# A change to a kernel

A Trainium2 kernel in Tile. Each change is traced through the code before it is run; then its result is given, and at the end why.

## The reference

~~~python
import numpy as np
import jax
import jax.numpy as jnp
def _softmax(x, axis=-1):
    return jax.nn.softmax(x, axis=axis)
def _gelu(x):
    return jax.nn.gelu(x, approximate=True)
def _silu(x):
    return jax.nn.silu(x)
def _sigmoid(x):
    return jax.nn.sigmoid(x)
def _layernorm(x, axis=-1, eps=1e-05):
    m = jnp.mean(x, axis=axis, keepdims=True)
    v = jnp.var(x, axis=axis, keepdims=True)
    return (x - m) / jnp.sqrt(v + eps)
def _scatter_add(tgt, idx, src, axis=0):
    return tgt.at[idx].add(src)
def _segment_sum(src, seg, n):
    return jax.ops.segment_sum(src, seg, n)
kernel_name = 'mk_gnn_resnorm_d2_gnn_r8_8b49ae'
def setup_inputs(seed: int=0):
    np.random.seed(seed)
    _w = jnp.asarray
    def _rec_inputs():
        import jax
        import jax.numpy as jnp
        _gk = jax.random.key(seed)
        x = -0.000202 + 1 * jax.random.normal(jax.random.fold_in(_gk, 1), (12500, 64), jnp.float32)
        src = jax.random.randint(jax.random.fold_in(_gk, 2), (400000,), 0, 12500, jnp.int32)
        dst = jnp.minimum((12500 * jax.random.uniform(jax.random.fold_in(_gk, 3), (400000,)) ** 2.0).astype(jnp.int32), 99999)
        _o = jnp.argsort(dst, stable=True)
        src = src[_o]
        dst = dst[_o]
        edge_attr_32 = -8.62073e-06 + 0.999901 * jax.random.normal(jax.random.fold_in(_gk, 11), (400000, 32), jnp.float32)
        return (x, src, dst, edge_attr_32)
    x, src, dst, edge_attr_32 = _rec_inputs()
    def _L0_gnn_setup():
        import jax, jax.numpy as jnp
        import numpy as np
        N_NODES = 12500
        N_EDGES = 125000
        NODE_DIM = 64
        EDGE_DIM = 32
        EPS = 1e-05
        SLOPE = 0.1
        def _mlp2(v, W1, b1, W2, b2):
            h = jax.nn.leaky_relu(v @ W1 + b1, negative_slope=SLOPE)
            return h @ W2 + b2
        key = jax.random.key(seed)
        ks = jax.random.split(key, 8)
        s = 0.05
        return {'x': jax.random.normal(ks[0], (N_NODES, NODE_DIM), dtype=jnp.float32), 'edge_attr': jax.random.normal(ks[1], (N_EDGES, EDGE_DIM), dtype=jnp.float32), 'W1n': jax.random.normal(ks[2], (NODE_DIM, 2 * NODE_DIM), dtype=jnp.float32) * s, 'b1n': jnp.zeros((2 * NODE_DIM,), dtype=jnp.float32), 'W2n': jax.random.normal(ks[3], (2 * NODE_DIM, NODE_DIM), dtype=jnp.float32) * s, 'b2n': jnp.zeros((NODE_DIM,), dtype=jnp.float32), 'W1e': jax.random.normal(ks[4], (EDGE_DIM, NODE_DIM), dtype=jnp.float32) * s, 'b1e': jnp.zeros((NODE_DIM,), dtype=jnp.float32), 'W2e': jax.random.normal(ks[5], (NODE_DIM, NODE_DIM), dtype=jnp.float32) * s, 'b2e': jnp.zeros((NODE_DIM,), dtype=jnp.float32), 'res_w': jnp.ones((1,), dtype=jnp.float32), 'dp_scale': jnp.ones((1,), dtype=jnp.float32), 'gamma': jnp.ones((NODE_DIM,), dtype=jnp.float32), 'beta': jnp.zeros((NODE_DIM,), dtype=jnp.float32), 'edge_index': jax.random.randint(ks[6], (2, N_EDGES), 0, N_NODES, dtype=jnp.int64) if jax.config.jax_enable_x64 else jax.random.randint(ks[6], (2, N_EDGES), 0, N_NODES, dtype=jnp.int32)}
    _L0_gnn_all = _L0_gnn_setup()
    _L0_gnn_in = {k: v for k, v in _L0_gnn_all.items() if k in ('W1n', 'b1n', 'W2n', 'b2n', 'W1e', 'b1e', 'W2e', 'b2e', 'res_w', 'dp_scale', 'gamma', 'beta')}
    del _L0_gnn_all
    def _L1_gnn_setup():
        import jax, jax.numpy as jnp
        import numpy as np
        N = 8192
        E = 131072
        K = 2
        key = jax.random.key(seed)
        k1, k2, k3, k4 = jax.random.split(key, 4)
        x = jax.random.normal(k1, (N, 64), dtype=jnp.float32)
        edge_index = jax.random.randint(k2, (2, E), 0, N, dtype=jnp.int64)
        W = jax.random.normal(k3, (64, 64), dtype=jnp.float32) * (1.0 / np.sqrt(64))
        b = jax.random.normal(k4, (64,), dtype=jnp.float32) * 0.01
        return {'x': x, 'edge_index': edge_index, 'W': W, 'b': b}
    _L1_gnn_all = _L1_gnn_setup()
    _L1_gnn_in = {k: v for k, v in _L1_gnn_all.items() if k in ('W', 'b')}
    del _L1_gnn_all
    return {'x': x, 'src': src, 'dst': dst, 'edge_attr_32': edge_attr_32, 'L0_gnn_W1n': _L0_gnn_in['W1n'], 'L0_gnn_b1n': _L0_gnn_in['b1n'], 'L0_gnn_W2n': _L0_gnn_in['W2n'], 'L0_gnn_b2n': _L0_gnn_in['b2n'], 'L0_gnn_W1e': _L0_gnn_in['W1e'], 'L0_gnn_b1e': _L0_gnn_in['b1e'], 'L0_gnn_W2e': _L0_gnn_in['W2e'], 'L0_gnn_b2e': _L0_gnn_in['b2e'], 'L0_gnn_res_w': _L0_gnn_in['res_w'], 'L0_gnn_dp_scale': _L0_gnn_in['dp_scale'], 'L0_gnn_gamma': _L0_gnn_in['gamma'], 'L0_gnn_beta': _L0_gnn_in['beta'], 'L1_gnn_W': _L1_gnn_in['W'], 'L1_gnn_b': _L1_gnn_in['b']}
def reference(x, src, dst, edge_attr_32, L0_gnn_W1n, L0_gnn_b1n, L0_gnn_W2n, L0_gnn_b2n, L0_gnn_W1e, L0_gnn_b1e, L0_gnn_W2e, L0_gnn_b2e, L0_gnn_res_w, L0_gnn_dp_scale, L0_gnn_gamma, L0_gnn_beta, L1_gnn_W, L1_gnn_b):
    import jax
    import jax.numpy as jnp
    def _L0_gnn_ref(x, edge_attr, W1n, b1n, W2n, b2n, W1e, b1e, W2e, b2e, res_w, dp_scale, gamma, beta, edge_index):
        import jax, jax.numpy as jnp
        import numpy as np
        N_NODES = 12500
        N_EDGES = 125000
        NODE_DIM = 64
        EDGE_DIM = 32
        EPS = 1e-05
        SLOPE = 0.1
        def _mlp2(v, W1, b1, W2, b2):
            h = jax.nn.leaky_relu(v @ W1 + b1, negative_slope=SLOPE)
            return h @ W2 + b2
        num_nodes = x.shape[0]
        x_t = _mlp2(x, W1n, b1n, W2n, b2n)
        e_t = _mlp2(edge_attr, W1e, b1e, W2e, b2e)
        src, dst = (edge_index[0], edge_index[1])
        msgs = x_t[src] * e_t * dp_scale
        aggregated = jax.ops.segment_sum(msgs, dst, num_segments=num_nodes)
        out = x + aggregated * res_w
        mu = jnp.mean(out, axis=-1, keepdims=True)
        var = jnp.mean(jnp.square(out - mu), axis=-1, keepdims=True)
        return (out - mu) * jax.lax.rsqrt(var + EPS) * gamma + beta
    def _L1_gnn_ref(x, edge_index, W, b):
        import jax, jax.numpy as jnp
        import numpy as np
        N = 8192
        E = 131072
        K = 2
        n = x.shape[0]
        loops = jnp.arange(n, dtype=edge_index.dtype)
        row = jnp.concatenate([edge_index[0], loops])
        col = jnp.concatenate([edge_index[1], loops])
        deg = jax.ops.segment_sum(jnp.ones_like(col, dtype=x.dtype), col, num_segments=n)
        deg_inv_sqrt = jnp.where(deg > 0, jax.lax.rsqrt(jnp.maximum(deg, 1e-12)), 0.0).astype(x.dtype)
        edge_weight = deg_inv_sqrt[row] * deg_inv_sqrt[col]
        h = x
        for _ in range(K):
            msgs = edge_weight[:, None] * h[col]
            h = jax.ops.segment_sum(msgs, row, num_segments=n)
        out = h @ W.T + b
        return out
    edge_index = jnp.stack([src, dst])
    x = _layernorm(x + _L0_gnn_ref(x, edge_attr_32, L0_gnn_W1n, L0_gnn_b1n, L0_gnn_W2n, L0_gnn_b2n, L0_gnn_W1e, L0_gnn_b1e, L0_gnn_W2e, L0_gnn_b2e, L0_gnn_res_w, L0_gnn_dp_scale, L0_gnn_gamma, L0_gnn_beta, edge_index), axis=-1)
    x = _layernorm(x + _L1_gnn_ref(x, edge_index, L1_gnn_W, L1_gnn_b), axis=-1)
    return x
_drawn_inputs = setup_inputs
def setup_inputs(seed=0):
    import zlib
    import numpy as np
    out = dict(_drawn_inputs(seed))
    spreads = {'L0_gnn_b1n': (0.0, 0.1),
     'L0_gnn_b2n': (0.0, 0.1),
     'L0_gnn_b1e': (0.0, 0.1),
     'L0_gnn_b2e': (0.0, 0.1),
     'L0_gnn_gamma': (1.0, 0.2),
     'L0_gnn_beta': (0.0, 0.1)}
    factors = {'L1_gnn_b': 4.86}
    for name, (base, spread) in spreads.items():
        noise = np.random.default_rng([zlib.crc32(name.encode()), seed]).standard_normal(out[name].shape)
        drawn = base * np.exp(spread * noise) if base else spread * noise
        out[name] = jnp.asarray(drawn.astype(out[name].dtype))
    for name, factor in factors.items():
        out[name] = (out[name] * factor).astype(out[name].dtype)
    return out
~~~

## The kernel

This version passes the check below. Parts that the changes do not touch are left out, as marked.

~~~python
import math
from contextlib import ExitStack
import numpy as np
import concourse.bass as bass
import concourse.tile as tile
from concourse import mybir
from concourse.bass import ds
from concourse.masks import make_identity
from concourse._compat import with_exitstack
F32 = mybir.dt.float32
BF16 = mybir.dt.bfloat16
FP8 = mybir.dt.float8e4
I16 = mybir.dt.int16
I32 = mybir.dt.int32
AF = mybir.ActivationFunctionType
ALU = mybir.AluOpType
AX = mybir.AxisListType
PSUM = bass.MemoryType.PSUM
P = 128
N = 12500
E = 400000
D = 64
ED = 32
H = 2 * D
EPS = 1e-5
SLOPE = 0.1
MAGIC = 12582912.0
SCC = 3
QC = 4 * SCC
NCH = E // P
NQ = -(-NCH // QC)
EPAD = NQ * QC * P
SEGQ = 16
NSEG = -(-NQ // SEGQ)
SEGC = SEGQ * QC
REL = 32
PAD_DST = 30000
NW = -(-N // P)
NPAD = NW * P
LASTK = N - (NW - 1) * P
RING = 7
LNW = 4
FA = 32
FB = 391
PITCH = FA * FB
NBLK = N // 4
Z = 5.5
ER = 128
NRUN = E // ER
NCAND = 36
EXT = 130
STG = 8
MAXDUP = 16
NBIG = 48
SC = 512
NSC = -(-PITCH // SC)
def _share(n):
    return math.sqrt(n / N)
def _plan_slots():
    cost = {1: 249, 2: 267, 4: 302}
    blocks = []
    for k in range(NBLK):
        best = None
        for w in (1, 2, 4):
            caps = []
            for g in range(4 // w):
                n = 4 * k + g * w
                p = _share(n + w) - _share(n)
                m = E * p
                caps.append(math.ceil((m + Z * math.sqrt(m * (1 - p))) / P))
            c = cost[w] * sum(caps)
            if best is None or c < best[0]:
                best = (c, w, caps)
        blocks.append(best)
    return blocks
def _plan_windows():
    res = []
    for q in range(NQ):
        lo_e, hi_e = q * QC * P, min((q + 1) * QC * P, E)
        def node(e, s):
            p = e / E
            p = min(max(p + s * 6.0 * math.sqrt(max(p * (1 - p), 0.0) / E), 0.0), 1.0)
            return min(N * p * p + s * 0.5, N - 1)
        res.append((int(max(node(lo_e, -1), 0) // P), int(node(hi_e, 1) // P)))
    return res
BLOCKS = _plan_slots()
QWIN = _plan_windows()
SGS = []
_hi = NW
for _n in (14, 14, 14, 14, 14, 12, 8, 4, 3, 1):
    SGS.append((_hi - _n, _hi))
# ... lines 92 to 98 stand in the diff
HT = 4
TROWS = NPAD + P
def _slot_tables():
    slots = []
    for k in range(NBLK - 1, -1, -1):
        _, w, caps = BLOCKS[k]
        for g in range(4 // w):
            for j in range(caps[g]):
                slots.append((k, w, g, j, j == caps[g] - 1))
    return slots
SLOTS = _slot_tables()
NSB = -(-len(SLOTS) // P)
SB4 = 4
NSBP = -(-NSB // SB4) * SB4
def _first_run(n):
    p = _share(n)
    e = E * p - 6.5 * math.sqrt(E * p * (1 - p)) - 2
    return min(max(int(e // ER), 0), NRUN - NCAND)
def slot_runs():
    r = np.zeros((NSBP * P,), np.int64)
    for i, (k, w, g, _, _) in enumerate(SLOTS):
        r[i] = _first_run(4 * k + g * w)
    return r.reshape(NSBP, P).T[:, :, None] + np.arange(NCAND)
def shape_tables():
    t = np.full((NSBP * P,), 20000.0, np.float32)
    j = np.zeros((NSBP * P,), np.float32)
    e = np.zeros((NSBP * P,), np.float32)
    for i, (k, w, g, jj, last) in enumerate(SLOTS):
        base = 4 * k + g * w
        t[i] = base
        j[i] = P * jj
        e[i] = base + w if last else 0.0
    tabs = [np.ascontiguousarray(v.reshape(NSBP, P).T) for v in (t, j, e)]
    first = slot_runs()[:, :, 0]
    used = tabs[0] < N
    tabs.append((first - 1).astype(np.float32))
    tabs.append(np.where(used & (first > 0), 0.5, -1.0).astype(np.float32))
    tabs.append(
        np.where(used & (first < NRUN - NCAND), NCAND - 0.5, NCAND + 1.0).astype(
            np.float32
        )
    )
    lo = np.array([[P * a for a, _ in QWIN]], np.float32)
    hi = np.array([[P * (b + 1) - 1 for _, b in QWIN]], np.float32)
    return tabs + [lo, hi]
@with_exitstack
def tile_fast(
    ctx: ExitStack,
    tc: tile.TileContext,
    flag: bass.AP,
    xpad: bass.AP,
    xT: bass.AP,
    srcs: bass.AP,
    dsts: bass.AP,
    dstn: bass.AP,
    base: bass.AP,
    base4: bass.AP,
    qlo: bass.AP,
    qhi: bass.AP,
    runs: bass.AP,
    cand: bass.AP,
    edges: bass.AP,
    slotT: bass.AP,
    slotJ: bass.AP,
    slotE: bass.AP,
    slotR: bass.AP,
    slotLo: bass.AP,
    slotHi: bass.AP,
    winlo: bass.AP,
    winhi: bass.AP,
    srcrow: bass.AP,
    ea: bass.AP,
    W1n: bass.AP,
    b1n: bass.AP,
    W2n: bass.AP,
    b2n: bass.AP,
    W1e: bass.AP,
    b1e: bass.AP,
    W2e: bass.AP,
    b2e: bass.AP,
# ... lines 179 to 186 left out
):
    nc = tc.nc
    xt_tab = tc.dram_tile([NPAD, D], F32, name="xt_tab")
    x1_tab = tc.dram_tile([P, NW, D], F32, name="x1_tab")
# ... lines 191 to 194 left out
    hop_tab = [tc.dram_tile([TROWS, D], F32, name=f"hop_tab{t}") for t in range(HT)]
# ... lines 196 to 198 left out
    keep = ctx.enter_context(tc.tile_pool(name="keep", bufs=1))
    gp = keep.tile([P, NW, 3, D], BF16, name="gp")
    hacc = keep.tile([P, NW, D], F32, name="hacc")
    dis = keep.tile([P, NW], F32, name="dis")
# ... lines 203 to 216 left out
    with tc.tile_pool(name="srch", bufs=2) as srch, tc.tile_pool(
        name="srch1", bufs=1
    ) as srch1, tc.tile_pool(name="ps0", bufs=4, space=PSUM) as ps0:
# ... lines 220 to 234 left out
        XC = 7 * P
# ... lines 236 to 249 left out
        with tc.high_priority():
            nc.vector.tensor_tensor(
                lt, cd, sT[:, :, None].to_broadcast([P, NSBP, NCAND]), op=ALU.is_lt
# ... lines 253 to 264 left out
        for c in range(0, NPAD // 2, XC):
            for h in range(2):
# ... lines 267 to 283 left out
                po = ps0.tile([P, XC // P, D], F32, name="po0")
                for i in range(XC // P):
                    nc.tensor.matmul(
                        po[:, i, :],
# ... lines 288 to 293 left out
                mlp_done = nc.vector.tensor_add(
                    xt, po, b2nt[:, None, :].to_broadcast([P, XC // P, D])
# ... lines 296 to 307 left out
        for k in range(0, NSBP, SB4):
            ks = slice(k, k + SB4)
            lt2 = srch.tile([P, SB4, ER], F32, name="lt2")
            nc.vector.tensor_tensor(
                lt2,
                run[:, ks, :],
                sT[:, ks, None].to_broadcast([P, SB4, ER]),
# ... lines 315 to 337 left out
        nc.vector.tensor_copy(iota_k, iota_f[:, :P, None].to_broadcast([P, P, KS]))
# ... lines 339 to 348 left out
        with tc.tile_pool(name="tmp0", bufs=1) as t0:
# ... lines 350 to 372 left out
        with tc.tile_pool(name="tmp1", bufs=1) as t1:
            r = t1.tile([1, D], F32, name="b2r")
            nc.sync.dma_start(r, b2e[None, :])
            for k in range(3):
# ... lines 377 to 383 left out
                nc.vector.tensor_copy(hw, h[:, None, :].to_broadcast([1, 2 * SCC, D]))
# ... lines 385 to 400 left out
        d2 = const.tile([P, NW], F32, name="d2")
# ... lines 402 to 428 left out
    lnp = main.enter_context(tc.tile_pool(name="lnp", bufs=1))
# ... lines 430 to 450 left out
    def load_seg(k):
# ... lines 452 to 460 left out
        nc.vector.tensor_tensor(
            rel.rearrange("p (s c) -> p s c", c=SCC),
            di.rearrange("p (s c) -> p s c", c=SCC),
            bs[:, :, None].to_broadcast([P, SEGQ * 4, SCC]),
# ... lines 465 to 534 left out
    def level1(q):
        def f():
# ... lines 537 to 539 left out
            nc.vector.tensor_tensor(
                oh,
                iota_f[:, None, :REL].to_broadcast([P, QC, REL]),
                rel[:, c0 : c0 + QC, None].to_broadcast([P, QC, REL]),
# ... lines 544 to 561 left out
    def level2(q):
        def f():
# ... lines 564 to 574 left out
            tot = tots.pop(q)
# ... lines 576 to 585 left out
    def layernorm(y, v, k):
# ... lines 587 to 589 left out
        nc.vector.tensor_sub(y, v, m[:, :k, None].to_broadcast([P, k, D]))
# ... lines 591 to 597 left out
        nc.vector.tensor_mul(y, y, r[:, :k, None].to_broadcast([P, k, D]))
# ... lines 599 to 605 left out
    def nodes(lo, hi):
        k = hi - lo
        ws = slice(lo, hi)
        acc = lnp.tile([P, LNW, D + 1], F32, name="accw", bufs=2)
        i = 0
        while i < k:
# ... lines 612 to 627 left out
        nc.vector.tensor_mul(y, y, gam[:, None, :].to_broadcast([P, k, D]))
        nc.vector.tensor_add(y, y, bet[:, None, :].to_broadcast([P, k, D]))
        nc.vector.tensor_add(y, y, xs)
        x1 = lnp.tile([P, LNW, D], F32, name="x1", bufs=2)[:, :k]
        layernorm(x1, y, k)
        deg = lnp.tile([P, LNW], F32, name="deg")
        nc.scalar.activation(deg[:, :k], acc[:, :, D], AF.Sqrt, bias=1.0)
        nc.vector.reciprocal(dis[:, ws], deg[:, :k])
        nc.vector.tensor_mul(d2[:, ws], dis[:, ws], dis[:, ws])
        g = lnp.tile([P, LNW, D], F32, name="lg")[:, :k]
        nc.vector.tensor_mul(g, x1, dis[:, ws, None].to_broadcast([P, k, D]))
        nc.vector.tensor_add(hacc[:, ws, :], hacc[:, ws, :], g)
        split3(g, ws, k)
        nc.vector.tensor_add(x1, x1, bb[:, None, :].to_broadcast([P, k, D]))
        nc.sync.dma_start(x1_tab[:, ws, :], x1)
# ... lines 643 to 655 left out
    def prepare(k4):
        ed = eds.pop(k4)
        src = ed[:, :, :P, 0]
        dst = ed[:, :, :P, 1]
        ks = slice(k4 * SB4, (k4 + 1) * SB4)
# ... lines 661 to 664 left out
        nc.vector.tensor_tensor(
            key, dst, sT[:, ks, None].to_broadcast([P, SB4, P]), op=ALU.subtract
# ... lines 667 to 693 left out
    def key_onehot(i):
        w = SLOTS[i][1]
        j0, n = i % P, 1
        while n < KS and i + n < len(SLOTS) and j0 + n < P and SLOTS[i + n][1] == w:
# ... lines 698 to 700 left out
        nc.vector.tensor_tensor(
            t[:, : w * FA, :n],
            iota_k[:, : w * FA, :n],
            keyT[:, None, j0 : j0 + n].to_broadcast([P, w * FA, n]),
# ... lines 705 to 713 left out
    def adjacency():
        i = 0
        stage = None
        for k in range(NBLK - 1, -1, -1):
# ... lines 718 to 726 left out
            for g in range(4 // w):
                rows = slice(g * w * FA, (g + 1) * w * FA)
                for j in range(caps[g]):
# ... lines 730 to 741 left out
                    nc.tensor.matmul(
                        pa[rows, :],
                        koh.pop(i),
# ... lines 745 to 747 left out
                        tile_position=(0, rows.start),
# ... lines 749 to 791 left out
    def scatter_start(pool, psum, psum1):
        tri = pool.tile([P, P, QC], BF16, name="tri")
        nc.vector.tensor_scalar(
            tri,
            iota_f[:, :P, None].to_broadcast([P, P, QC]),
# ... lines 797 to 820 left out
    def scatter_seg(k):
# ... lines 822 to 829 left out
        nc.vector.tensor_tensor(
            w.rearrange("p (s c) -> p s c", c=SCC),
            di.rearrange("p (s c) -> p s c", c=SCC),
            bs[:, :, None].to_broadcast([P, SEGQ * 4, SCC]),
# ... lines 834 to 836 left out
        nc.vector.tensor_tensor(
            key,
            w.rearrange("p (q c) -> p q c", c=QC),
            spc["kofs"][:, None, :].to_broadcast([P, SEGQ, QC]),
# ... lines 841 to 850 left out
        nc.vector.scalar_tensor_tensor(row, si, float(NW), w, op0=ALU.mult, op1=ALU.add)
        spc["segs"][k] = [t.rearrange("p (q c) -> p q c", c=QC) for t in (sn, row)]
        spc["segs"][k].append(key)
    def scatter_prep(q, ct, first):
# ... lines 855 to 863 left out
        nc.vector.tensor_tensor(
            sel, row, sn[:, None, :].to_broadcast([P, P, QC]), op=ALU.is_equal
# ... lines 866 to 877 left out
        nc.vector.tensor_tensor(
            oh,
            iota_k[:, :, :QC],
            key[:, None, :].to_broadcast([P, P, QC]),
# ... lines 882 to 896 left out
    def load_adj(pool, sg, c):
        lo, hi = SGS[sg]
        w = min(SC, PITCH - c * SC)
        t = pool.tile([P, SGMAX, SC], FP8, name="at")
        full = (min(hi * P, N) - lo * P) // P
        nc.sync.dma_start(
            t[:, :full, :w],
            adj[sg][: full * P, c * SC : c * SC + w].rearrange("(w p) s -> p w s", p=P),
        )
        if full < hi - lo:
            nc.sync.dma_start(
                t[:LASTK, full, :w], adj[sg][full * P :, c * SC : c * SC + w]
            )
        return t
    def hop_mms(acc, t, lo, hi, c, first):
        w = min(SC, PITCH - c * SC)
        mms = []
        n = hi - lo
        def hm(i, start):
            kk = LASTK if lo + i == NW - 1 else P
# ... lines 917 to 924 left out
        def lw(i):
            kk = LASTK if lo + i == NW - 1 else P
# ... lines 927 to 944 left out
    def hop1():
        pend = []
        for sg in range(len(SGS)):
            while not (
# ... lines 949 to 955 left out
            for c in range(NSC):
                if c + 2 < NSC:
                    tiles[c + 2] = load_adj(hopp, sg, c + 2)
                acc = psH.tile([P, SC], F32, name="hacc_p")
                w = min(SC, PITCH - c * SC)
                for f in hop_mms(acc, tiles.pop(c), *SGS[sg], c, True):
                    f()
                    yield 240
                ev = hevp.tile([P, SC], F32, name="hev")
                nc.scalar.copy(ev[:, :w], acc[:, :w])
                pend.append((ev, c, w))
                if len(pend) > 1:
                    combine(*pend.pop(0))
                    yield 700
        while pend:
            combine(*pend.pop(0))
            yield 700
        half = SGMAX * SC
        ts = []
        for c in range(0, PITCH, half):
            w = min(half, PITCH - c)
            t = hopp.tile([P, half], FP8, name="at")
            nc.sync.dma_start(t[:, :w], adj[sg][:, c : c + w])
            ts.append(t)
        yield 0
        while ln_done[0] > 0:
            yield None
        GB = SC // D
        late = [j for j in range(0, NW, GB) if j + GB > W0]
        for j0 in late + list(range(0, late[0], GB)):
            n = min(GB, NW - j0)
            if j0 // GB % 2:
# ... lines 988 to 991 left out
            for j in range(j0, j0 + n):
                t, c = ts[j * P // half], j * P % half
                m = min(P, PITCH - j * P)
                for k in range(3):
                    nc.tensor.matmul(
                        pc[:m, j - j0, :],
# ... lines 998 to 1003 left out
            nc.vector.tensor_add(
                hacc[:, j0 : j0 + full, :], hacc[:, j0 : j0 + full, :], pc[:, :full, :]
            )
            if full < n:
                nc.vector.tensor_add(
                    hacc[:m, NW - 1, :], hacc[:m, NW - 1, :], pc[:m, full, :]
                )
            yield 1000
    def combine(ev, c, w):
        pc = psC.tile([P, SC // P, D], F32, name="pc")
# ... lines 1014 to 1018 left out
        j0 = c * SC // P
        full = w // P
        nc.vector.tensor_add(
            hacc[:, j0 : j0 + full, :], hacc[:, j0 : j0 + full, :], pc[:, :full, :]
        )
        if w % P:
            m = w % P
            nc.vector.tensor_add(
                hacc[:m, j0 + full, :], hacc[:m, j0 + full, :], pc[:m, full, :]
            )
    order = list(range(NQ - 1, -1, -1))
    ln_done = [NW]
    a_gen = adjacency()
    h_gen = hop1()
    a_total = sum(bk[0] + 20 for bk in BLOCKS)
# ... lines 1034 to 1042 left out
    def zero_table(i):
        assert ln_done[0] > NW // 2 and not a_done
        j0, j1 = (0, NW // 2) if i % 2 == 0 else (NW // 2, NW)
        tab = hop_tab[i // 2]
        nc.sync.dma_start(
            tab[:NPAD].rearrange("(p j) d -> p j d", j=NW)[:, j0:j1, :],
            hacc[:, : j1 - j0, :],
# ... lines 1050 to 1058 left out
    groups = [(h - LNW, h) for h in range(NW, LNW, -LNW)]
# ... lines 1060 to 1067 left out
    sparse = list(range(NQ - 1, Q0 - 1, -1))
    for t in range(NQ + 3):
# ... lines 1070 to 1080 left out
        if 0 <= t - ZERO < 2 * HT:
# ... lines 1082 to 1087 left out
        for f in units:
# ... lines 1089 to 1091 left out
            while a_live and a_spent < a_goal:
# ... lines 1093 to 1098 left out
            while h_live and h_budget > 0:
# ... lines 1100 to 1108 left out
        if a_spent >= a_total:
            if not spc:
                counts.close()
                scatter_start(
                    main.enter_context(tc.tile_pool(name="spp", bufs=1)),
# ... lines 1114 to 1122 left out
        if q_done is not None:
            top = QWIN[q_done - 1][1] if q_done > 0 else -1
            while groups and groups[0][0] > top:
                lo, hi = groups.pop(0)
# ... lines 1127 to 1129 left out
    assert next(a_gen, None) is None
    with tc.high_priority(PRIO):
        for c in h_gen:
            assert c is not None
    assert not groups
# ... lines 1135 to 1137 left out
    nc.vector.tensor_scalar(
        g4, qn[:, Q0:], 1.0 - P * W0, 0.0, op0=ALU.add, op1=ALU.max
# ... lines 1140 to 1146 left out
    if dbg is not None:
        nc.sync.dma_start(dbg["hacc"], hacc)
        nc.sync.dma_start(dbg["dis"], dis)
# ... lines 1150 to 1152 left out
    h2 = ctx.enter_context(tc.tile_pool(name="h2", bufs=2))
    h2k = ctx.enter_context(tc.tile_pool(name="h2k", bufs=1))
# ... lines 1155 to 1159 left out
    dense = [(lo, min(lo + DW, W0)) for lo in range(0, W0, DW)]
    def load_dense(lo, hi, c):
        t = h2a.tile([P, DW, SC], FP8, name="at2")
        w = min(SC, PITCH - c * SC)
        for sg, (a, z) in enumerate(SGS):
            a0, z0 = max(a, lo), min(z, hi)
            if a0 < z0:
                nc.sync.dma_start(
                    t[:, a0 - lo : z0 - lo, :w],
                    adj[sg][
                        (a0 - a) * P : (z0 - a) * P, c * SC : c * SC + w
# ... lines 1171 to 1177 left out
    def sp_load(q):
        ct = h2.tile([P, QC, P], FP8, name="ct2", bufs=4)
# ... lines 1180 to 1187 left out
    def sp_add(q):
        g = h2.tile([P, 3, D], BF16, name="g4t", bufs=3)
# ... lines 1190 to 1194 left out
        )
        ct = cts.pop(q)
        tot = h2.tile([P, QC, D], F32, name="tot2", bufs=3)
        real = min(QC, NCH - q * QC)
        for u in range(0, real, 6):
            n = min(6, real - u)
            pt = psT.tile([P, 6, D], F32, name="pt2")
            for i in range(n):
                for k in range(3):
                    nc.tensor.matmul(
                        pt[:, i, :],
                        ct[:, u + i, :],
                        g[:, k, :],
                        start=(k == 0),
                        stop=(k == 2),
                    )
            nc.scalar.copy(tot[:, u : u + n, :], pt[:, :n, :])
        for i in range(real):
            nc.gpsimd.indirect_dma_start(
                out=hop_tab[(q * QC + i) % HT],
                out_offset=bass.IndirectOffsetOnAxis(ap=first[:, q - Q0, i : i + 1], axis=0),
                in_=tot[:, i, :],
                in_offset=None,
                compute_op=ALU.add,
            )
    SPRE = 3
    GW = 8
    G2 = 4
    GWB = 2
    gwf = h2k.tile([P, NW - W0, D], F32, name="gwf")
    def scaled(lo, hi):
        g = h2.tile([P, GW, D], F32, name="g2", bufs=G2)[:, : hi - lo]
        nc.vector.tensor_mul(
            g,
            hacc[:, lo:hi, :],
            d2[:, lo:hi, None].to_broadcast([P, hi - lo, D]),
        )
        return g
    def product(lo, hi):
        k = hi - lo
        g = scaled(lo, hi)
        gw = gwf[:, lo - W0 : hi - W0]
        for i in range(0, k, 2):
            n = min(2, k - i)
            pt = psC.tile([P, P], F32, name="pc2")
            nc.tensor.transpose(
                pt[: n * D], g[:, i : i + n, :].rearrange("p w d -> p (w d)"), ident
            )
            gt = h2.tile([P, P], F32, name="gt")
            nc.scalar.copy(gt[: n * D], pt[: n * D])
            pw = psT.tile([P, 2, D], F32, name="pt2")
            nc.tensor.matmul(
                pw[:, :n], gt[: n * D], wtd[: n * D, :n], start=True, stop=True
            )
            nc.scalar.copy(gw[:, i : i + n, :], pw[:, :n])
        parts = h2.tile([P, GW, 3, D], BF16, name="gwp", bufs=GWB)
        r = g
        nc.scalar.copy(parts[:, :k, 0, :], gw)
        nc.vector.tensor_sub(r, gw, parts[:, :k, 0, :])
        nc.scalar.copy(parts[:, :k, 1, :], r)
        nc.vector.tensor_sub(r, r, parts[:, :k, 1, :])
        nc.scalar.copy(parts[:, :k, 2, :], r)
        r0 = 1 + (lo - W0) * P
        nc.sync.dma_start(
            gw_tab[r0 : r0 + k * P].rearrange("(w p) d -> p w d", p=P),
            parts[:, :k].rearrange("p w t d -> p w (t d)"),
        )
    tiles = {}
    for c in range(1):
        tiles[c] = [load_dense(*d, c) for d in dense]
    for q in sparse[:SPRE]:
        sp_load(q)
    prods = [(max(W0, hi - GW), hi) for hi in range(NW, W0, -GW)]
    splits = [(lo, min(lo + GW, W0)) for lo in range(0, W0, GW)]
    ORDER = "spppsspssssssss"
    for o in ORDER:
        if o == "p" and prods:
            product(*prods.pop(0))
        elif o == "s" and splits:
            lo, hi = splits.pop(0)
# ... lines 1275 to 1335 stand in the diff
            nc.scalar.activation(vv, yy, AF.Square)
            nc.vector.tensor_reduce(mm, vv, AX.X, ALU.add)
            nc.scalar.activation(mm, mm, AF.Sqrt, bias=eps_c[:rows], scale=1.0 / D)
            nc.vector.reciprocal(mm, mm)
            nc.vector.tensor_mul(yy, yy, mm[:, :, None].to_broadcast([rows, k, D]))
            if rows < P:
                nc.sync.dma_start(out[a * P : a * P + rows, :], yy[:, 0, :])
            else:
                nc.sync.dma_start(
                    out[a * P : z * P, :].rearrange("(w p) d -> p w d", p=P), yy
                )
    sp = list(sparse)
# ... lines 1348 to 1354 stand in the diff
    for c in range(NSC):
        if c + 1 < NSC:
            tiles[c + 1] = [load_dense(*d, c + 1) for d in dense]
        w = min(SC, PITCH - c * SC)
        acc = ps2.tile([P, SC], F32, name="acc2")
        ts = tiles.pop(c)
        for t, (lo, hi) in zip(ts, dense):
            for f in hop_mms(acc, t, lo, hi, c, lo == 0):
                f()
            credit += RATE / len(dense)
            while credit > 0 and sp_done < len(sp):
                credit -= 1
                with tc.high_priority(PRIO2):
                    if sp_next < len(sp):
                        sp_load(sp[sp_next])
# ... lines 1370 to 1375 stand in the diff
            wi = wi0 + j
            nc.tensor.matmul(
                acc[:, j * P : j * P + m],
                gp[:, wi, 0:2, :].rearrange("p t d -> p (t d)"),
                identb[:, :m],
                start=False,
                stop=False,
                skip_group_check=True,
            )
        for j in range(max(0, min(-(-w // P), W0 - wi0))):
            m = min(P, w - j * P)
            h = j % 2
            nc.tensor.matmul(
                acc[D * h : D * (h + 1), j * P : j * P + m],
                gp[:, wi0 + j, 2, :],
                identb[:, :m],
                start=False,
                stop=False,
                skip_group_check=True,
                tile_position=(0, D * h),
# ... lines 1396 to 1408 stand in the diff
    pf = ps3.tile([1, 1], F32, name="po")
    nc.tensor.matmul(pf, top, ones_f, start=True, stop=True)
    ff = h2.tile([1, 1], F32, name="ff", bufs=1)
    nc.vector.tensor_scalar(ff, pf, 0.5, None, op0=ALU.is_gt)
    nc.vector.tensor_copy(flag, ff)
NP = 125
NJ = 100
NROWS = P * NJ
C = 25
S = 5
G = 5
CE = C * P
IT = E // (S * CE)
NT = 4
JB = 20
@with_exitstack
def tile_general(
    ctx: ExitStack,
    tc: tile.TileContext,
    x: bass.AP,
    xT: bass.AP,
    src: bass.AP,
    dst: bass.AP,
    src_c: bass.AP,
    dst_c: bass.AP,
    ea: bass.AP,
    W1n: bass.AP,
    b1n: bass.AP,
    W2n: bass.AP,
    b2n: bass.AP,
    W1e: bass.AP,
    b1e: bass.AP,
    W2e: bass.AP,
    b2e: bass.AP,
    res_w: bass.AP,
    dp_scale: bass.AP,
    gamma: bass.AP,
    beta: bass.AP,
    WT: bass.AP,
    b: bass.AP,
    out: bass.AP,
):
    nc = tc.nc
    xt_tab = tc.dram_tile([N, D], F32, name="gen_xt_tab")
    g_tab = [tc.dram_tile([N, D], F32, name=f"g_tab{h}") for h in range(2)]
    msg_acc = [tc.dram_tile([NROWS, D + 1], F32, name=f"msg_acc{t}") for t in range(NT)]
    hop_acc = [
        [tc.dram_tile([NROWS, D], F32, name=f"hop_acc{h}_{t}") for t in range(NT)]
        for h in range(2)
    ]
    src_first = tc.dram_tile([IT, P, S * C], I32, name="src_first")
    def slots(tab, np_=NP):
        return tab.rearrange("(p j) d -> p j d", j=NJ)[:np_]
    consts = ctx.enter_context(tc.tile_pool(name="consts", bufs=1))
    ident = consts.tile([P, P], F32, name="ident")
    make_identity(nc, ident)
    tri = consts.tile([P, P], F32, name="tri")
    nc.gpsimd.memset(tri, 1.0)
    nc.gpsimd.affine_select(
        out=tri,
        in_=tri,
        pattern=[[-1, P]],
        compare_op=ALU.is_gt,
        fill=0.0,
        base=0,
        channel_multiplier=1,
    )
    spare = consts.tile([P, 1], F32, name="spare")
    nc.gpsimd.iota(
        spare,
        pattern=[[0, 1]],
        base=N,
        channel_multiplier=1,
        allow_small_or_imprecise_dtypes=True,
    )
    ones_row = consts.tile([1, P], F32, name="ones_row")
    nc.gpsimd.memset(ones_row, 1.0)
    with tc.tile_pool(name="zeros", bufs=1) as zpool:
        zeros = zpool.tile([P, NJ * (D + 1)], F32, name="zeros")
        nc.vector.memset(zeros, 0.0)
# ... lines 1489 to 1498 left out
    with tc.tile_pool(name="nw", bufs=1) as nw, tc.tile_pool(
        name="nwork", bufs=2
    ) as nwork, tc.tile_pool(name="nps", bufs=2, space=PSUM) as nps:
# ... lines 1502 to 1508 left out
        nc.sync.dma_start(b2, b2n[None, None, :].to_broadcast([1, G, D]))
        for blk in range(NJ // JB):
# ... lines 1511 to 1526 left out
            for k in range(JB // G):
                po = nps.tile([NP, G, D], F32, name="pon")
                nc.tensor.matmul(po, ones_row[:, :NP], b2, start=True, stop=False)
                for i in range(G):
                    nc.tensor.matmul(
                        po[:, i, :],
# ... lines 1533 to 1537 left out
                nc.vector.tensor_copy(xt[:, k * G : (k + 1) * G, :], po)
            nc.sync.dma_start(slots(xt_tab)[:, blk * JB : (blk + 1) * JB, :], xt)
    def selection(pool, idx_row, idx_f, s):
# ... lines 1541 to 1545 left out
        nc.vector.tensor_tensor(
            sel,
            row,
            idx_f[:, s * C : (s + 1) * C, None].to_broadcast([P, C, P]),
# ... lines 1550 to 1552 left out
    def firsts(pool, sel, idx_f, first, s):
        cols = slice(s * C, (s + 1) * C)
        low = pool.tile([P, C, P], F32, name="low", bufs=1)
        nc.vector.tensor_mul(low, sel, tri[:, None, :].to_broadcast([P, C, P]))
# ... lines 1557 to 1578 left out
    with tc.tile_pool(name="ew", bufs=1) as ew, tc.tile_pool(
        name="eidx", bufs=1
    ) as eidx, tc.tile_pool(name="ework", bufs=2) as ework, tc.tile_pool(
        name="eps", bufs=2, space=PSUM
    ) as eps:
# ... lines 1584 to 1592 left out
        with tc.For_i(0, IT) as it:
# ... lines 1594 to 1600 left out
            for s in range(S):
# ... lines 1602 to 1630 left out
                for g in range(C // G):
# ... lines 1632 to 1641 left out
                    cg = slice(g * G, (g + 1) * G)
# ... lines 1643 to 1657 left out
    keep = ctx.enter_context(tc.tile_pool(name="keep", bufs=1))
    x1 = keep.tile([NP, NJ, D], F32, name="x1")
    gs = keep.tile([NP, NJ, D], F32, name="gs")
    dis = keep.tile([NP, NJ], F32, name="dis")
    eps_c = keep.tile([NP, 1], F32, name="eps_c")
    nc.vector.memset(eps_c, EPS)
    def wide(v):
        return v[:, :, None].to_broadcast([NP, JB, D])
# ... lines 1666 to 1676 left out
    def accumulated(pool, tabs, js, width):
        parts = []
        for t in range(NT):
            a = pool.tile([NP, JB, width], F32, name=f"acc{t}")
            nc.sync.dma_start(a, slots(tabs[t])[:, js, :])
            parts.append(a)
        while len(parts) > 1:
# ... lines 1684 to 1687 left out
    blocks = [slice(k * JB, (k + 1) * JB) for k in range(NJ // JB)]
    with tc.tile_pool(name="n1w", bufs=1) as n1w, tc.tile_pool(
        name="n1", bufs=2
    ) as n1:
# ... lines 1692 to 1700 left out
        for js in blocks:
            xs = n1.tile([NP, JB, D], F32, name="xs")
            nc.sync.dma_start(xs, x[:, js, :])
            acc = accumulated(n1, msg_acc, js, D + 1)
# ... lines 1705 to 1710 left out
            nc.vector.tensor_mul(y, y, gam[:, None, :].to_broadcast([NP, JB, D]))
            nc.vector.tensor_add(y, y, bet[:, None, :].to_broadcast([NP, JB, D]))
            nc.vector.tensor_add(y, y, xs)
            layernorm(n1, x1[:, js, :], y)
            deg = n1.tile([NP, JB], F32, name="deg")
            nc.scalar.activation(deg, acc[:, :, D], AF.Sqrt, bias=1.0)
            nc.vector.reciprocal(dis[:, js], deg)
            nc.vector.tensor_mul(gs[:, js, :], x1[:, js, :], wide(dis[:, js]))
            nc.sync.dma_start(slots(g_tab[0])[:, js, :], gs[:, js, :])
    for h in range(2):
        with tc.tile_pool(name=f"hidx{h}", bufs=1) as hidx, tc.tile_pool(
            name=f"hwork{h}", bufs=2
        ) as hwork, tc.tile_pool(name=f"hps{h}", bufs=4, space=PSUM) as hps:
# ... lines 1724 to 1764 left out
        if h == 0:
            with tc.tile_pool(name="n2", bufs=2) as n2:
                for js in blocks:
                    acc = accumulated(n2, hop_acc[0], js, D)
                    nc.vector.tensor_add(acc, acc, gs[:, js, :])
                    nc.vector.tensor_mul(acc, acc, wide(dis[:, js]))
                    nc.vector.tensor_mul(gs[:, js, :], acc, wide(dis[:, js]))
                    nc.sync.dma_start(slots(g_tab[1])[:, js, :], gs[:, js, :])
    with tc.tile_pool(name="n3w", bufs=1) as n3w, tc.tile_pool(
        name="n3", bufs=2
    ) as n3, tc.tile_pool(name="n3p", bufs=2, space=PSUM) as n3p:
# ... lines 1776 to 1781 left out
        nc.vector.tensor_add(x1b, x1, bb[:, None, :].to_broadcast([NP, NJ, D]))
        for js in blocks:
            acc = accumulated(n3, hop_acc[1], js, D)
            nc.vector.tensor_add(acc, acc, gs[:, js, :])
            nc.vector.tensor_mul(acc, acc, wide(dis[:, js]))
            v = n3.tile([NP, JB, D], F32, name="v")
            for q in range(JB // 4):
# ... lines 1789 to 1798 left out
                for r in range(2):
                    po = n3p.tile([NP, 2, D], F32, name=f"po{r}")
                    rows = slice(r * D, (r + 1) * D)
                    for i in range(2):
                        nc.tensor.matmul(
                            po[:, i, :], hT[rows, i, :], wt[rows, :], start=True, stop=True
                        )
                    vs = v[:, 4 * q + r : 4 * q + 4 : 2, :]
                    xq = js.start + 4 * q
                    nc.vector.tensor_add(vs, po, x1b[:, xq + r : xq + 4 : 2, :])
            y = n3.tile([NP, JB, D], F32, name="y")
            layernorm(n3, y, v)
            nc.sync.dma_start(out[:, js, :], y)
# ... lines 1812 to 1890 left out
def in_order(tc):
# ... lines 1892 to 1895 left out
    for ins in list(tc.nc.cur_bb.bb.instructions):
# ... lines 1897 to 1933 left out
~~~

## The check

Each version is built for the chip and then run in the instruction-level simulator with its race detector on. The run must end, and the outputs must be finite and agree with the reference within bounds. A version can fail by a data race, a semaphore race, a deadlock, NaN or inf, wrong values, a read of memory that it has not written, or a refusal by the build. The simulator fills memory that was never written with NaN and refuses most reads of bytes that still belong to an earlier tile. Tile gives a tile its slot at its first write; tiles of one tag take their slots in the order in which the code first writes them, while other ready work may be reordered; a deadlock over slots is found when the kernel is built.

## Change 1, to the kernel above

~~~diff
--- before.py
+++ after.py
@@ -92,7 +92,7 @@
     _hi -= _n
 assert _hi == 0
 SGMAX = max(b - a for a, b in SGS)
-W0 = 73
+W0 = 74
 Q0 = min(q for q in range(NQ) if QWIN[q][1] >= W0)
 SROWS = (NW - W0) * P
 DW = 14
@@ -1275,61 +1275,66 @@
             last_split = split3(scaled(lo, hi), slice(lo, hi), hi - lo)
     assert not prods and not splits
     vs = hacc
+    FB_ = 8
     def rows_of(j0, n):
         full = min(n, NW - 1 - j0)
         parts = [(P, j0, j0 + full)] if full else []
         if full < n:
             parts.append((LASTK, NW - 1, NW))
         return parts
+    def begin(j0, n):
+        z = j0 + n
+        nc.sync.dma_start(vs[:, j0:z, :], x1_tab[:, j0:z, :])
+        i = max(j0, W0)
+        if i < z:
+            g = gwf[:, i - W0 : z - W0]
+            nc.vector.tensor_mul(
+                g, g, dis[:, i:z, None].to_broadcast([P, z - i, D])
+            )
+            nc.vector.tensor_add(vs[:, i:z], vs[:, i:z], g)
     def partial(ev, c, w):
         n = -(-w // P)
         j0 = c * SC // P
-        x1 = h2.tile([P, SC // P, D], F32, name="x1l")[:, :n]
-        nc.sync.dma_start(x1, x1_tab[:, j0 : j0 + n, :])
         po = ps3.tile([P, SC // P, D], F32, name="po")
         for j in range(n):
             m = min(P, w - j * P)
             nc.tensor.matmul(
                 po[:m, j, :], ev[:, j * P : j * P + m], wt2, start=True, stop=True
             )
+        t = h2.tile([P, SC // P, D], F32, name="pot")
         for rows, a, z in rows_of(j0, n):
-            nc.vector.tensor_copy(vs[:rows, a:z], po[:rows, a - j0 : z - j0])
-            i = max(a, W0)
-            if i < z:
-                nc.vector.tensor_add(
-                    vs[:rows, i:z], vs[:rows, i:z], gwf[:rows, i - W0 : z - W0]
-                )
+            js = slice(a - j0, z - j0)
             nc.vector.tensor_mul(
-                vs[:rows, a:z],
-                vs[:rows, a:z],
+                t[:rows, js],
+                po[:rows, js],
                 dis[:rows, a:z, None].to_broadcast([rows, z - a, D]),
             )
-            nc.vector.tensor_add(vs[:rows, a:z], vs[:rows, a:z], x1[:rows, a - j0 : z - j0])
-    def finish(j0, n):
-        FB_ = 8
+            nc.vector.tensor_add(vs[:rows, a:z], vs[:rows, a:z], t[:rows, js])
+    def scattered(j0, n):
         ts = []
         for t in range(HT):
-            a = h2.tile([P, FB_, D], F32, name=f"ht{t}", bufs=1)
+            a = h2.tile([P, FB_, D], F32, name=f"ht{t}", bufs=1)[:, :n]
             nc.sync.dma_start(
-                a[:, :n],
+                a,
                 hop_tab[t][:NPAD].rearrange("(p w) d -> p w d", w=NW)[:, j0 : j0 + n, :],
             )
             ts.append(a)
+        for i in range(1, HT, 2):
+            nc.gpsimd.tensor_add(ts[i - 1], ts[i - 1], ts[i])
+        for i in range(2, HT, 2):
+            nc.vector.tensor_add(ts[0], ts[0], ts[i])
+        js = slice(j0, j0 + n)
+        nc.vector.tensor_mul(
+            ts[0], ts[0], dis[:, js, None].to_broadcast([P, n, D])
+        )
+        nc.vector.tensor_add(vs[:, js], vs[:, js], ts[0])
+    def norm(j0, n):
         y = h2.tile([P, FB_, D], F32, name="y2", bufs=1)
         m = h2.tile([P, FB_], F32, name="m2")
         for rows, a, z in rows_of(j0, n):
             k = z - a
             js = slice(a - j0, z - j0)
-            q = [t[:rows, js] for t in ts]
-            for i in range(1, HT, 2):
-                nc.gpsimd.tensor_add(q[i - 1], q[i - 1], q[i])
-            for i in range(2, HT, 2):
-                nc.vector.tensor_add(q[0], q[0], q[i])
             vv, yy, mm = vs[:rows, a:z], y[:rows, js], m[:rows, js]
-            nc.vector.tensor_mul(
-                q[0], q[0], dis[:rows, a:z, None].to_broadcast([rows, k, D])
-            )
-            nc.vector.tensor_add(vv, vv, q[0])
             nc.vector.tensor_reduce(mm, vv, AX.X, ALU.add)
             nc.vector.tensor_scalar(mm, mm, 1.0 / D, None, op0=ALU.mult)
             nc.vector.tensor_sub(yy, vv, mm[:, :, None].to_broadcast([rows, k, D]))
@@ -1348,7 +1353,8 @@
     sp_next = SPRE
     sp_done = 0
     PRIO2 = 400
-    FINISH = [(j, min(8, NW - j)) for j in range(0, NW, 8)]
+    blocks = [(j, min(FB_, NW - j)) for j in range(0, NW, FB_)]
+    to_begin, to_scatter, to_norm = list(blocks), list(blocks), list(blocks)
     RATE = 1.7
     credit = 1.5
     pend = None
@@ -1370,6 +1376,8 @@
                         sp_next += 1
                     sp_add(sp[sp_done])
                     sp_done += 1
+            if sp_done == len(sp) and not to_begin and to_scatter:
+                scattered(*to_scatter.pop(0))
         wi0 = c * SC // P
         for j in range(max(0, min(-(-w // P), W0 - wi0))):
             m = min(P, w - j * P)
@@ -1396,13 +1404,24 @@
             )
         ev = h2.tile([P, SC], F32, name="ev2")
         nc.scalar.copy(ev[:, :w], acc[:, :w])
+        if to_begin:
+            begin(*to_begin.pop(0))
         if pend:
             partial(*pend)
+            done = pend[1] * SC // P + SC // P
+            while (
+                to_norm
+                and sum(to_norm[0]) <= done
+                and len(to_norm) > len(to_scatter)
+            ):
+                norm(*to_norm.pop(0))
         pend = (ev, c, w)
+    assert sp_done == len(sp) and not to_begin
+    while to_scatter:
+        scattered(*to_scatter.pop(0))
     partial(*pend)
-    assert sp_done == len(sp)
-    for j0, n in FINISH:
-        finish(j0, n)
+    for j0, n in to_norm:
+        norm(j0, n)
     top = h2.tile([P, 1], F32, name="ctop", bufs=1)
     nc.vector.tensor_reduce(top, chk, AX.X, ALU.max)
     nc.vector.tensor_scalar(top, top, 0.5, None, op0=ALU.is_gt)
~~~

### Trace

Step 1. Hunks in order.
- `W0 = 74`: moves Q0, SROWS, `gwf`, `dense`, `prods`, `splits`, and the identity-matmul bounds.
- New `FB_ = 8` and `begin`: DMA from x1_tab into `hacc` (as `vs`), scales `gwf` in place, adds it.
- `partial`: drops tag "x1l", adds tag "pot", multiplies out of PSUM "po", adds into `vs`.
- `finish` is split into `scattered` (tags ht0..ht3, hop_tab reads) and `norm` (tags y2, m2).
- Lists `blocks`, `to_begin`, `to_scatter`, `to_norm` replace FINISH.
- The chunk loop calls `scattered` inside the dense loop, then `begin`, `partial`, and `norm` when allowed.
- The tail drains the scatters, runs the last `partial`, then the remaining norms.

Step 2. W0 sizes. NW = ceil(12500/128) = 98, LASTK = 12500 - 97·128 = 84. `dense` is (0,14), (14,28), ..., (56,70), (70,74): still six tiles, the last with 4 windows, within DW = 14. (70,74) lies inside the SGS entry (70,84), so `load_dense` takes rows 0..512 of it. `prods` from range(98, 74, -8) is (90,98), (82,90), (74,82). `splits` has ten entries, ending in (72,74). ORDER holds four p and eleven s, so both lists empty and `assert not prods and not splits` holds. In hop1, `late` is the starts j with j + 8 > 74: 72, 80, 88, 96, the same list that 73 gives.

Step 3. Is each self term counted once around window 74? Chunk 18 has wi0 = 72. The identity matmuls run for j in range(min(4, 74-72)) = 0, 1, so windows 72 and 73. Windows 74 and 75 get theirs from `gwf`, which `product(74, 82)` writes at gwf[:, 0:8]. `split3(scaled(72,74), ...)` covers the gp parts of 72 and 73. No window is counted twice or missed. The gather index uses `1.0 - P * W0` with max 0, and `r0 = 1 + (lo - W0) * P`, so both follow W0. The allocation of gw_tab and the matmul pairing in `hop_mms` are left out. The pairing now sees n = 4, while hop1 already passes an SGS width of 4.

Step 4. Does the sparse work still finish in the loop? NQ = ceil(3125/12) = 261. QWIN[q][1] ≥ 74 needs p + 6 sigma of about 0.8705; sigma is about 0.00053, so p is about 0.867, and at 0.00384 per q, Q0 is about 225 and len(sp) about 36. Credit starts at 1.5 and gains 1.7/6 = 0.283 per dense step over 25·6 = 150 steps, 44 in all. Element 36 needs credit above 35, reached at step 119, in c = 19. `assert sp_done == len(sp)` holds.

Step 5. `begin` destroys `hacc`; does someone still need the old value? NSC = ceil(12512/512) = 25, and there are 13 blocks, so begins occur at c = 0..12. The readers of the old contents are `scaled` in `product` and in the splits, and the dbg DMA; all stand before the chunk loop. The matmuls in the loop read `gp`, a separate tile. `sp_add` reads ct and gathered rows. Tile orders the DMA write behind the recorded reads of the same tile slices, so early issue of the DMA is held by semaphores.

Step 6. What does `begin` bring in? x1_tab[:, j0:z, :] is [P, n, 64] and fits vs[:, j0:z]. It is written on all partitions by `nodes` through `nc.sync.dma_start(x1_tab[:, ws, :], x1)`, with the bias bb already added. Block 9 is j0 = 72, z = 80, i = 74: gwf[:, 0:6] times dis[:, 74:80], six windows on both sides. Block 12 is 96..98: gwf[:, 22:24] of a 24-window tile. Each gwf column is scaled once. Partitions 84..127 of window 97 are now multiplied too: `dis[:, ws]` is written by a full-partition reciprocal, and `gwf` by copies of all rows of `pw`. Neither is unwritten.

Step 7. Does `partial` meet a begun block? At c = 1, begin(8,8) follows begin(0,8), then partial covers 0..3. At c = 12, begin(96,2), then partial of chunk 11 covers 44..47. At c = 24, partial covers 92..95; the last call covers 96 and 97. The begun range, 8(c+1), always exceeds 4c. Last chunk: w = 12512 - 12288 = 224, n = 2, parts (128, 96, 97) and (84, 97, 98). `po` row counts are 128 and 96, so the 84 rows read are written. `t[:rows, js]` is written by the multiply before the add reads the same slice. The multiply has one PSUM input and one SBUF input on VectorE with fp32 output to SBUF; the Trainium skill's PSUM page allows one tensor input from PSUM. Both operands start at partition 0.

Step 8. Can `scattered` read hop_tab too soon? It needs `sp_done == len(sp) and not to_begin`, so every indirect add is ahead of it in the code. The DRAM tile dependency makes the sync DMA wait for completion, which matters because the DMA page says queue order does not order DMAs. The first call comes in c = 19 at step 119; the thirteenth at step 131, in c = 21. The layout "(p w) d" with w = NW matches the zeroing layout and `row = si * NW + w`. Whole-tile arithmetic also covers partitions 84..127 of window 97, whose rows are among the NPAD rows that zero_table fills. For block 12, `[:, :n]` gives two windows, all loaded.

Step 9. Engines in `scattered`. GpSimd adds ts[1] into ts[0] and ts[3] into ts[2]; all SBUF. VectorE then adds ts[2], scales by dis, and adds to vs. Cross-engine reads are tracked by tile. One slot per ht tag: the next block's load waits for the last read of the previous block's tile, which needs nothing later. High-priority sp_add calls precede all scatters and do not use ht. No slot cycle appears.

Step 10. May `norm` run before a contribution arrives, given that `Square` overwrites vv? `len(to_norm) > len(to_scatter)` says the head block has been scattered; `sum(to_norm[0]) <= done`, with done = 4c after partial(c-1), says all its windows have their product. At c = 20, done = 80: some six or seven blocks are scattered and normed. At c = 24, done = 96 permits (88,8) but not (96,2), whose sum is 98. The tail runs the last partial first, then norm(96,2). No later add touches a normed block: partial only goes upward and each scatter pops once.

Step 11. Arithmetic: old was (po + gwf)·dis + x1 + hop·dis. New is x1 + gwf·dis + po·dis + hop·dis. Same sum, reordered in fp32. Names: `w` and `t` in the chunk loop are not rebound by the helpers, since those are locals; `FB_` is set before use. Space: "pot" is as large as "x1l" was, ht and y2 keep their size, and gwf shrinks by 256 bytes.

Step 12. Weighing. No fault followed. The riskiest new access is the early reload of `hacc` by `begin`, with in-place Square in `norm` second. The first is closed by `assert not prods and not splits` standing before the loop, the second by `len(to_norm) > len(to_scatter)` with `sum(to_norm[0]) <= done`. What remains open is the unseen code that depends on W0 and Q0. The forecast is that the version passes.

Verdict before the run: it passes the check (chance of passing: 88 in 100).

### Result

The version passed the check.

## Why change 1 passed

A near version gave wrong values:

~~~text
output 0 (12500, 64): relative error 2.387e-02 (under 2e-2 is asked for); farthest at (12244, 55): 0.9524539113044739 for 0.43659600615501404
~~~

From that version to this one:

~~~diff
--- before.py
+++ after.py
@@ -1377,5 +1377,5 @@
                     sp_add(sp[sp_done])
                     sp_done += 1
-            if sp_done == len(sp) and to_scatter:
+            if sp_done == len(sp) and not to_begin and to_scatter:
                 scattered(*to_scatter.pop(0))
         wi0 = c * SC // P
@@ -1405,5 +1405,5 @@
         ev = h2.tile([P, SC], F32, name="ev2")
         nc.scalar.copy(ev[:, :w], acc[:, :w])
-        while to_begin and to_begin[0][0] < (c + 1) * SC // P:
+        if to_begin:
             begin(*to_begin.pop(0))
         if pend:
~~~

Likely the easiest place to break is the order of writers of `vs`, which is `hacc`. `begin` stores into it by DMA from `x1_tab`; `scattered` and `partial` only add. Any addition made before the block's `begin` is erased. This rule comes from the code: Tile keeps the written order of these conflicting accesses to `vs`, so both orders are race-free, but only one is right.

Here `if to_begin` starts one of 13 blocks per chunk, at c = 0 to 12, and `not to_begin` bars every scatter until all have begun. `partial` trails too: at c = 12 it covers only windows 44 to 47.

The near version began a block only when `to_begin[0][0] < (c + 1) * SC // P`, so blocks (88, 8) and (96, 2) began at c = 22 and c = 24. Its scatters lacked `not to_begin`. With 36 sparse groups done at step 119, one scatter per step puts those two blocks at steps 130 and 131, in c = 21. Their later `begin` erased the scattered hop sums. The message fits: row 12244 is window 95, inside (88, 8), finite but wrong, with relative error 2.387e-02. The message names no cause; the schedule is recounted from the code.

On a chip. No chip run of this version is shown, and a pass in the simulator leaves that open.

The trace in hindsight. The forecast was right. Step 7 showed that each `partial` meets a begun block, and step 8 quoted the condition `not to_begin`, but used it only for the reads of `hop_tab`. No step said that a scatter ahead of `begin` would be overwritten, and step 12 named other lines as the closing ones.

Step 10 is false in "some six or seven blocks are scattered": scatters run at steps 119 to 126 by the end of c = 20, which is eight blocks.

The pass settles, for the simulator, the open doubt about the unseen code that depends on `W0` and `Q0`.

To carry over. When an accumulator's initial store is moved among its additions and the loops are paced separately, compute for each block the trip of its store and of its first addition; ordered accesses can still lose a term.
